# A change to a kernel

A Trainium2 kernel in raw Bass. Each change is traced through the code before it is run; then its result is given, and at the end why.

## The inputs

From the reference program:

~~~python
kernel_name = 'mk_conv_preact_d4_conv_nchw256_r4_29c0bb'
~~~

The reference program's inputs, by name, type and shape:

~~~text
x: float32 [16, 64, 16, 16]
L0_conv_od1_ca: float32 [16, 64]
L0_conv_od1_fs: float32 [64, 16]
L0_conv_od1_fc: float32 [64, 16]
L0_conv_od1_ff: float32 [64, 16]
L0_conv_od1_fw: float32 [64, 16]
L0_conv_od1_sp: float32 [1, 64, 3, 3]
L0_conv_od1_W: float32 [64, 64]
L0_conv_bn1_g: float32 [64]
L0_conv_bn1_b: float32 [64]
L0_conv_bn1_m: float32 [64]
L0_conv_bn1_v: float32 [64]
L0_conv_od2_ca: float32 [16, 64]
L0_conv_od2_fs: float32 [64, 16]
L0_conv_od2_fc: float32 [64, 16]
L0_conv_od2_ff: float32 [128, 16]
L0_conv_od2_fw: float32 [128, 16]
L0_conv_od2_sp: float32 [1, 64, 3, 3]
L0_conv_od2_W: float32 [128, 64]
L0_conv_bn2_g: float32 [128]
L0_conv_bn2_b: float32 [128]
L0_conv_bn2_m: float32 [128]
L0_conv_bn2_v: float32 [128]
L0_conv_proj_w: float32 [64, 128]
L0_conv_bn3_g: float32 [64]
L0_conv_bn3_b: float32 [64]
L0_conv_bn3_m: float32 [64]
L0_conv_bn3_v: float32 [64]
L0_conv_ca_w1: float32 [4, 64]
L0_conv_ca_w2: float32 [64, 4]
L0_conv_sa_w: float32 [1, 2, 7, 7]
L1_conv_Wk: float32 [64, 64]
L1_conv_bk: float32 [64]
L1_conv_Wq: float32 [64, 64]
L1_conv_bq: float32 [64]
L1_conv_Wv: float32 [64, 64]
L1_conv_bv: float32 [64]
L1_conv_Wr: float32 [64, 64]
L1_conv_br: float32 [64]
L1_conv_w_dw: float32 [64, 2]
L2_conv_W3: float32 [64, 64, 3, 3]
L2_conv_W1: float32 [64, 64]
L2_conv_b: float32 [64, 8]
L3_conv_w_qk: float32 [128, 64]
L3_conv_qk_g: float32 [128]
L3_conv_qk_b: float32 [128]
L3_conv_qk_m: float32 [128]
L3_conv_qk_v: float32 [128]
L3_conv_w_v: float32 [64, 64]
L3_conv_v_g: float32 [64]
L3_conv_v_b: float32 [64]
L3_conv_v_m: float32 [64]
L3_conv_v_v: float32 [64]
L3_conv_w_pe: float32 [64, 1, 5, 5]
L3_conv_pe_g: float32 [64]
L3_conv_pe_b: float32 [64]
L3_conv_pe_m: float32 [64]
L3_conv_pe_v: float32 [64]
L3_conv_w_proj: float32 [64, 64]
L3_conv_pr_g: float32 [64]
L3_conv_pr_b: float32 [64]
L3_conv_pr_m: float32 [64]
L3_conv_pr_v: float32 [64]
~~~

## The kernel

This version passes the check below. Parts that the changes do not touch are left out, as marked.

~~~python
from contextlib import ExitStack
import numpy as np
import concourse.bass as bass
from concourse import mybir
P = 128
C = 64
NB = 16
NP = NB // 2
W = 16
HW = W * W
CH = NP // 2
NG = NP // 2
GB = 2 * NG
NK = HW // P
HEADS = 8
HD = C // HEADS
AREA = 4
AP_ = HW // AREA
NT = NP * AREA
# ... lines 20 to 26 stand in the diff
          ("K7", NK * 2 * HW),
          ("Wk", 128), ("Wq", 128), ("Wv", 128), ("Wr", 128), ("bv_row", 128), ("bq_row", 128), ("w0_row", 128),
          ("w1_row", 128),
          ("W3", 9 * 128), ("Wc", 128),
          ("qW", 128), ("kW", 128), ("vW", 128), ("pW", 128)]
BN1, BN2, BN3, BNQ, BNK, BNV, BNPE, BNPR = range(8)
PE_HALF = 8
NBN = 10
PARAM = [("g", NBN), ("b", NBN), ("m", NBN), ("v", NBN), ("bk", 1), ("br", 1), ("w0", 1), ("hb", 8), ("pe", 25), ("pe4", 10)]
def places(table):
    at, out = 0, {}
    for name, n in table:
        out[name] = (at, at + n)
        at += n
    return out, at
PE_ROWS = 4
KM_ACT = 5
KM_DVE = HEADS - KM_ACT
STEPS_MORE = 9
DVE_TAPS = [(dy, dx) for dy in range(PE_ROWS, 5) for dx in range(5)]
ND = len(DVE_TAPS)
def level_step(jj, s):
    return jj if s == 0 else 2 + 2 * jj + s - 1
CHAIN = ([("norm", 0)] + [(n, 0) for n in ("ctx", "gate", "taps", "conv", "sum", "spread")] + [("y1",)]
         + [(n, 1) for n in ("ctx", "gate", "taps", "conv", "sum", "spread")]
         + [("y2", 0), ("y2", 1), ("y3", 0), ("y3", 1), ("mlp1",), ("mlp2",), ("h4T", 0), ("h4T", 1), ("conv7",),
            ("add", 0), ("add", 1)]
         + [("norm", 1), ("in1", 0), ("in1", 1), ("pyramid",), ("levels", 0), ("levels", 1), ("levels_T", 0),
            ("levels_T", 1), ("scores1", 0), ("scores1", 1), ("mix", 0), ("mix", 1), ("out1", 0), ("out1", 1)]
         + [("norm", 2), ("het", 0), ("het", 1)])
LAG = 2
SCHEDULE = []
for n in range(len(CHAIN) + LAG):
# ... lines 60 to 66 left out
rest = [(*step, 1) for step in CHAIN[CHAIN.index(("het", 0)) - LAG:CHAIN.index(("het", 0))]]
# ... lines 68 to 77 left out
def program(nc, x_in, const_in, shift_in, weight_in, param_in, out):
# ... lines 79 to 85 left out
    const_at, const_n = places(CONST)
    weight_at, weight_n = places(WEIGHT)
    param_at, param_n = places(PARAM)
    with ExitStack() as ctx:
        def sb(name, cols, dt=F32):
            return ctx.enter_context(nc.sbuf_tensor(name, [P, cols], dt))[:, :]
        def sem(name):
            return ctx.enter_context(nc.semaphore(name))
# ... lines 94 to 97 left out
        const = sb("const", const_n)
        weight = sb("weight", weight_n)
        param = sb("param", param_n)
        shift = sb("shift", NK * 324, BF16).rearrange("p (k y x) -> p k y x", k=NK, y=18)
        def cst(name):
            return const[:, const_at[name][0]:const_at[name][1]]
        def wt(name):
            return weight[:, weight_at[name][0]:weight_at[name][1]]
        def par(name):
            return param[:, param_at[name][0]:param_at[name][1]]
        ident = cst("ident")
        K7 = wt("K7").rearrange("p (k c n) -> p k c n", k=NK, c=2)
        lap = [None, cst("lap1").rearrange("p (k n) -> p k n", k=NK), cst("lap2").rearrange("p (k n) -> p k n", k=NK)]
# ... lines 111 to 120 left out
        bn_s, bn_t, bn_ve = sm(NBN), sm(NBN), sm(NBN)
# ... lines 122 to 167 left out
                             for i in range(a, b)] for a, b in ((0, 2), (2, 5)))
        used[0] += 5 * HW
        assert used[0] <= AREA_COLS // 2
        taps3 = [[sb(f"taps3_{i}{g}", 3 * taps_n, BF16) for g in range(2)] for i in range(2)]
        used[0] = 0
        xn1 = pairs()
        xT = tokens_of_pairs()
        lT = [xT] + [tokens_of_pairs() for _ in range(2)]
        ek = pairs()
        ekT = tokens_of_pairs()
        vT = pairs(HW, "p (t k c) -> p t k c", k=NK)
        qT = pairs(HW, "p (t k c) -> p t k c", k=NK)
        q1 = xn1
        e_l = [pairs(), pairs(), ek]
        e_lT = [tokens_of_pairs() for _ in range(3)]
        att = pairs(384, "p (t s c) -> p t s c", s=3)
        ctxT = pairs(128)
        mix, mix2 = e_l[0], e_l[1]
        wr_s = sb("wr_s", 128)
        used[0] = 0
        xn3 = take(NP * HW).rearrange("p (t n) -> p t n", t=NP)
        qb = take(NT * 128).rearrange("p (t b n) -> p t b n", t=NT, b=2)
        k3 = take(2 * 512).rearrange("p (s n) -> p s n", s=2)
        km = take(2 * 8 * 512).rearrange("p (s t h m) -> p s t h m", s=2, t=8, h=HEADS)
        va = take(NT * 144).rearrange("p (t b h e) -> p t b h e", t=NT, b=2, h=HEADS, e=9)
        NE = 4
        s_sub = take(NE * 512).rearrange("p (r n) -> p r n", r=NE)
        e3 = take(NE * 512).rearrange("p (r n) -> p r n", r=NE)
        e3T = take(NE * 512).rearrange("p (r n) -> p r n", r=NE)
        ob = take(8 * 128).rearrange("p (t b c) -> p t b c", t=8, b=2)
        acc, opp, yout = (xn_pad.rearrange("p t y x -> p (t y x)")[:, a * HW:b * HW].rearrange("p (s n) -> p s n", n=HW)
                          for a, b in ((0, 4), (4, 6), (6, 10)))
# ... lines 200 to 207 stand in the diff
                 "xmean_ready y1_mm h1_ready y2_mm h2_ready y3_mm h3_ready max_ready mean_ready mlp1_mm mlp1_ready "
                 "mlp2_mm cag_ready h4_ready h4T_mm sT_part sT_ready conv7_mm map3_ready map3_mm  "
                 "k_mm  kbias_ready ek_ready ekT_mm ekT_ready xT_mm xT_ready vT_mm vT_ready qT_mm ql_ready "
                 " qsub_ready qexp_ready   qsm_ready q_mm q_ready "
                 "lT_mm lT_ready l_mm  a_mm amask_ready ctxT_ready "
                 "amax_ready arec_ready att_ready cw_mm mix_ready y1out_mm  "
                 "het_mm q3_mm q3_ready k3_mm k3_ready km_act km_dve  v3_mm v3_ready twice_ready va_mm va_ready pe_mm acc_start acc_step "
                 "s_mm smax_ready ssub_ready e3_ready e3T_mm e3T_ready o_mm orec_ready ob_ready oT_mm opp_ready "
                 "y3out_mm xt_ready yout_ready dve_small").split()
        S = {n: sem(n) for n in names}
        (half_ready, bn_ve_ready, bn_pow_ready, bias_ready, bn_ready, row_ready, zero_ready, zero3_ready, diag_ready, pe4_ready, hetw_ready,
         xmean_ready, y1_mm, h1_ready, y2_mm, h2_ready, y3_mm, h3_ready, max_ready, mean_ready, mlp1_mm, mlp1_ready,
         mlp2_mm, cag_ready, h4_ready, h4T_mm, sT_part, sT_ready, conv7_mm, map3_ready, map3_mm,
         k_mm, kbias_ready, ek_ready, ekT_mm, ekT_ready, xT_mm, xT_ready, vT_mm, vT_ready, qT_mm, ql_ready,
         qsub_ready, qexp_ready, qsm_ready, q_mm, q_ready,
         lT_mm, lT_ready, l_mm, a_mm, amask_ready, ctxT_ready,
         amax_ready, arec_ready, att_ready, cw_mm, mix_ready, y1out_mm,
         het_mm, q3_mm, q3_ready, k3_mm, k3_ready, km_act, km_dve, v3_mm, v3_ready, twice_ready, va_mm, va_ready, pe_mm, acc_start, acc_step,
         s_mm, smax_ready, ssub_ready, e3_ready, e3T_mm, e3T_ready, o_mm, orec_ready, ob_ready, oT_mm, opp_ready,
         y3out_mm, xt_ready, yout_ready, dve_small) = (S[n] for n in names)
        (ctx_mm, ctx_ready, gate_mm, gate_ready, dyn_ready, taps_mm, split_ready, conv_mm, conv_ready, sum_mm, map_ready,
         map_mm, xs_ready) = ([sem(f"{n}{i + 1}") for i in range(2)] for n in (
             "ctx_mm", "ctx_ready", "gate_mm", "gate_ready", "dyn_ready", "taps_mm", "split_ready", "conv_mm",
             "conv_ready", "sum_mm", "map_ready", "map_mm", "xs_ready"))
        lbias_ready, el_ready, elT_mm, elT_ready = ([sem(f"{n}_{g}") for g in range(2)] for n in (
            "lbias_ready", "el_ready", "elT_mm", "elT_ready"))
        x_ready = [sem(f"x{l}_ready") for l in range(1, 4)]
        gn_mv, gn_avg, gn_var, gn_pow, gn_coef, xn_ready = (
            [sem(f"{n}_{g}") for g in range(2)] for n in ("gn_mv", "gn_avg", "gn_var", "gn_pow", "gn_coef", "xn_ready"))
        ring = {"bulk": [0, 1, 2, 3, 4, 5], "small": [6, 7]}
        claimed = {"bulk": 0, "small": 0}
        reader = {}
        where = {}
        def claim(pe, key, sem_of_reader, value, kind="bulk"):
            n = ring[kind][claimed[kind] % len(ring[kind])]
            claimed[kind] += 1
            if n in reader:
                pe.wait_ge(*reader[n])
            reader[n] = (sem_of_reader, value)
            where[key] = n
            return n
        block = ctx.enter_context(nc.Block())
        @block.tensor
        def _(pe):
            mm, tr = nc.tensor.matmul, nc.tensor.transpose
# ... lines 253 to 259 stand in the diff
            conv_in = [(xn0, ctx1, xmean, "ca1", "gates1", 4), (h1, ctx2, hsum1, "ca2", "gates2", 6)]
            def context(i, g):
                _, _, ctx_src, ca, _, _ = conv_in[i]
                if i == 0:
                    pe.wait_ge(xmean_ready, g + 1)
                    pe.wait_ge(w_early, 16)
                else:
                    pe.wait_ge(h1_ready, NG * (g + 1))
                n = claim(pe, ("ctx", i, g), ctx_ready[i], g + 1, "small")
                mm(bank(n, 0, NG)[0:32, :], wt(ca), ctx_src[:, NG * g:NG * (g + 1)], start=True, stop=True)\
                    .then_inc(ctx_mm[i], 1)
            def gates(i, g):
                _, ctx_, _, _, gates_w, n_gates = conv_in[i]
                pe.wait_ge(ctx_ready[i], g + 1)
                n = claim(pe, ("gate", i, g), gate_ready[i], g + 1, "small")
                for k in range(n_gates):
                    last = mm(bank(n, k * NG, (k + 1) * NG), wt(gates_w)[0:32, k * 128:(k + 1) * 128],
                              ctx_[0:32, NG * g:NG * (g + 1)], start=True, stop=True)
                last.then_inc(gate_mm[i], 1)
            def tap_sums(i, g):
                src = conv_in[i][0]
                pe.wait_ge(dyn_ready[i], 3 * g + 1)
                pe.wait_ge(*((xn_ready[g], NG), (h1_ready, NG * (g + 1)))[i])
                n = claim(pe, ("taps", i, g), split_ready[i], 3 * g + 3)
                for k in range(NK):
                    for tt in range(NG):
                        at = (k * NG + tt) * 18
                        last = mm(bank(n, at, at + 18), src[:, NG * g + tt, k * 128:(k + 1) * 128],
                                  wsps[i][:, NG * g + tt, :], start=True, stop=True)
                last.then_inc(taps_mm[i], 1)
            def shift_taps(i, g):
                pe.wait_ge(split_ready[i], 3 * g + 3)
                if i == 0:
                    pe.wait_ge(shift_loaded, 16)
                n = claim(pe, ("conv", i, g), conv_ready[i], g + 1)
                t3 = taps3[i][g].rearrange("p (k t i) -> p k t i", k=NK, t=9)
                for k in range(NK):
                    for tap in range(9):
                        dy, dx = tap // 3, tap % 3
                        last = mm(bank(n, 0, HW)[0:3 * GB, :], t3[:, k, tap, :],
                                  shift[:, k, dy:dy + W, dx:dx + W], start=(k == 0 and tap == 0),
                                  stop=(k == NK - 1 and tap == 8))
# ... lines 302 to 307 stand in the diff
            def spread_map(i, jj, g, map_mm_, reader_):
                j = 2 * g + jj
                n = claim(pe, ("map", i, j), reader_, j + 1)
                for q in range(2):
                    tt = 2 * jj + q
                    last = mm(bank(n, q * HW, (q + 1) * HW), cst("spread")[0:GB, tt * 128:(tt + 1) * 128],
                              gate_map[i][g][0:GB, :], start=True, stop=True)
                last.then_inc(map_mm_, 1)
            def spread(i, g):
                pe.wait_ge(map_ready[i], g + 1)
                for jj in range(2):
                    spread_map(i, jj, g, map_mm[i], xs_ready[i])
            def y1(g):
                for j in (2 * g, 2 * g + 1):
                    pe.wait_ge(xs_ready[0], j + 1)
                    n = claim(pe, ("y1", j), h1_ready, 2 * j + 2)
                    for q in range(2):
                        t = 2 * j + q
                        last = mm(bank(n, q * HW, (q + 1) * HW), wd1[:, t, :], xs0[:, t, :], start=True, stop=True)
                    last.then_inc(y1_mm, 1)
            def y2(jj, g):
                j = 2 * g + jj
                pe.wait_ge(xs_ready[1], j + 1)
                for t in (2 * j, 2 * j + 1):
                    for b in range(2):
                        n = claim(pe, ("y2", t, b), h2_ready, 2 * t + b + 1)
                        half = slice(64 * b, 64 * b + 64)
                        mm(bank(n, 0, HW), wd2[half, t, :], hs1[half, t, :], start=True, stop=True).then_inc(y2_mm, 1)
            def y3(jj, g):
                j = 2 * g + jj
                for t in (2 * j, 2 * j + 1):
                    pe.wait_ge(h2_ready, 2 * t + 2)
                    n = claim(pe, ("y3", t), h3_ready, t + 1)
# ... lines 341 to 355 left out
            def tokens4(jj, g):
                j = 2 * g + jj
                n = claim(pe, ("h4T", j), sT_part, 2 * j + 2)
                for q in range(2):
                    t = 2 * j + q
                    pe.wait_ge(h4_ready, t + 1)
                    for k in range(NK):
                        at = (q * NK + k) * 128
                        last = tr(bank(n, at, at + 128), h4[:, t, k * 128:(k + 1) * 128], ident)
                last.then_inc(h4T_mm, 1)
            def conv7(g):
                pe.wait_ge(sT_ready, g + 1)
                pe.wait_ge(w_late, 16)
# ... lines 369 to 377 left out
            def in1(jj, g):
# ... lines 379 to 382 left out
                for q, t in enumerate(ts):
                    for k in range(NK):
                        at = (q * NK + k) * 128
                        last = tr(bank(n, at, at + 128), xn1[:, t, k * 128:(k + 1) * 128], ident)
# ... lines 387 to 398 left out
            def pyramid(g):
                pe.wait_ge(xT_ready, 2 * g + 2)
                for s in (1, 2):
                    for jn in range(NK):
                        step = (g * 2 + s - 1) * NK + jn
                        n = claim(pe, ("lT", step), lT_ready, step + 1)
# ... lines 405 to 409 left out
            def level_back(j, s):
                g = j // 2
                pe.wait_ge(lT_ready, (g * 2 + s) * NK)
                step = j * 2 + s - 1
                n = claim(pe, ("l", step), el_ready[g], 2 * level_step(j % 2, s) + 2)
                for q in range(2):
                    for k in range(NK):
                        at = (q * NK + k) * 128
                        last = tr(bank(n, at, at + 128), lT[s][:, k, 2 * j + q, :], ident)
                last.then_inc(l_mm, 1)
            def exp_T(j, s):
                g = j // 2
                step = level_step(j % 2, s)
                pe.wait_ge(el_ready[g], 2 * step + 2)
                n = claim(pe, ("elT", g, step), elT_ready[g], step + 1)
                for q in range(2):
                    for k in range(NK):
                        at = (q * NK + k) * 128
                        last = tr(bank(n, at, at + 128), e_l[s][:, 2 * j + q, k * 128:(k + 1) * 128], ident)
                last.then_inc(elT_mm[g], 1)
            def keys_T(j):
                pe.wait_ge(ek_ready, 2 * j + 2)
                n = claim(pe, ("ekT", j), ekT_ready, j + 1)
                for q in range(2):
                    for k in range(NK):
                        at = (q * NK + k) * 128
                        last = tr(bank(n, at, at + 128), ek[:, 2 * j + q, k * 128:(k + 1) * 128], ident)
# ... lines 437 to 455 left out
            def queries(j):
                pe.wait_ge(qsm_ready, j + 1)
                n = claim(pe, ("q", j), q_ready, j + 1)
                for q in range(2):
                    for k in range(NK):
                        at = (q * NK + k) * 128
                        last = tr(bank(n, at, at + 128), qT[:, 2 * j + q, k, :], ident)
# ... lines 463 to 515 left out
            def block3_v(t, kind):
# ... lines 517 to 519 left out
                for a in range(AREA):
                    last = tr(bank(n, a * 128, (a + 1) * 128), v_twice[:, (4 * t + a) % 8, :, :].rearrange("p r m -> p (r m)"),
                              ident)
# ... lines 523 to 543 left out
            def probs_T(u):
                pe.wait_ge(e3_ready, u + 1)
                n = claim(pe, ("e3T", u), e3T_ready, u + 1, "T")
                for hp in range(HEADS // 2):
                    last = tr(bank(n, hp * 128, (hp + 1) * 128), e3[:, u % NE, hp * 128:(hp + 1) * 128], ident)
# ... lines 549 to 565 left out
            def back3(t):
                pe.wait_ge(ob_ready, 2 * t + 2)
                n = claim(pe, ("oT", t), opp_ready, t + 1, "M")
                for a in range(AREA):
                    last = mm(bank(n, a * AP_, (a + 1) * AP_), ob[:, (4 * t + a) % 8, :, :].rearrange("p b c -> p (b c)"),
                              cst("fold"), start=True, stop=True)
# ... lines 572 to 580 left out
            for u in range(NT + STEPS_MORE):
# ... lines 582 to 588 left out
                if j + 1 < CH and r in (0, 2, 4):
# ... lines 590 to 592 left out
                if r == 6 and j + 1 < CH:
                    block3_v(2 * (j + 1), "M")
                if u == 1 or (r == 0 and 1 <= j < CH):
                    block3_v(2 * j + 1, "pos")
                if j < CH and 2 <= r < 7:
# ... lines 598 to 605 left out
        def _(dve):
# ... lines 607 to 609 left out
            def step(ins):
                small_n[0] += 1
                ins.then_inc(dve_small, 1)
                dve.wait_ge(dve_small, small_n[0])
# ... lines 614 to 627 left out
            def gn_variance(l, g):
# ... lines 629 to 633 left out
                step(v.tensor_tensor(gn_d[l][:, c], mv[l][:, c, 0], avg[:, :, 0], ALU.subtract))
                step(v.tensor_tensor(gn_d2[l][:, c], gn_d[l][:, c], gn_d[l][:, c], ALU.mult))
                v.scalar_tensor_tensor(out=gn_ve[l][:, c], in0=gn_d2[l][:, c], scalar=GN_EPS, in1=avg[:, :, 1],
                                       op0=ALU.add, op1=ALU.add).then_inc(gn_var[g], 1)
            def gn_coefs(l, g):
                dve.wait_ge(gn_pow[g], l + 1)
                n = where[("gn", l, g)]
                avg = bank(n, 0, 8).rearrange("p (t s) -> p t s", t=4)
                c = slice(4 * g, 4 * g + 4)
                v.scalar_tensor_tensor(out=gn_nb[l][:, c], in0=avg[:, :, 0], scalar=-1.0, in1=gn_rs[l][:, c],
                                       op0=ALU.mult, op1=ALU.mult).then_inc(gn_coef[g], 1)
            def gn_apply(l, t, dst):
                dve.wait_ge(gn_coef[t // NG], l + 1)
                src = X[:, t, :]
                if len(dst.shape) == 3:
                    src = src.rearrange("p (y x) -> p y x", y=W)
                v.tensor_scalar(dst, src, gn_rs[l][:, t:t + 1], gn_nb[l][:, t:t + 1], ALU.mult, ALU.add)\
                    .then_inc(xn_ready[t // NG], 1)
            dve.wait_ge(param_loaded, 16)
            v.tensor_scalar(bn_ve, par("v"), 1e-5, None, ALU.add).then_inc(bn_ve_ready, 1)
            def later_norm(l, g, dst):
                gn_variance(l, g)
                gn_coefs(l, g)
                for t in range(NG * g, NG * (g + 1)):
                    gn_apply(l, t, dst(t))
            def norm(l, g):
                if l == 0:
                    for t in range(NG * g, NG * (g + 1)):
                        gn_stats(0, t, x_loaded[t // 2], 16)
                    gn_aggr(0, g)
                    gn_variance(0, g)
                    gn_coefs(0, g)
                    c = slice(NG * g, NG * (g + 1))
# ... lines 667 to 677 stand in the diff
                    dve.wait_ge(zero_ready, 1)
                    later_norm(2, g, lambda t: xn_pad[:, t, 1:17, 1:17])
                else:
                    dve.wait_ge(y1out_mm, NP)
                    later_norm(3, g, lambda t: xn3[:, t, :])
            def context(i, g):
                dve.wait_ge(ctx_mm[i], g + 1)
# ... lines 685 to 692 stand in the diff
                                gate[:, 0, c].unsqueeze(2).broadcast_to([P, NG, 18]), ALU.mult)\
                    .then_inc(dyn_ready[i], 1)
                v.tensor_tensor((wd1, wd2)[i][:, c, :], wt(("W1", "W2")[i]).unsqueeze(1).broadcast_to([P, NG, 128]),
                                gate[:, 1, c].unsqueeze(2).broadcast_to([P, NG, 128]), ALU.mult)\
                    .then_inc(dyn_ready[i], 1)
                m = i + 1
                afw, sa = ((afw1, sa1), (afw2, sa2))[i]
                step(v.tensor_tensor(afw[:, :, c], gate[:, 2:2 + m, c], gate[:, 2 + m:2 + 2 * m, c], ALU.mult))
                bn = (BN1, BN2)[i]
                v.tensor_scalar(sa[:, :, c], afw[:, :, c], bn_s[:, bn:bn + 1], None, ALU.mult)\
                    .then_inc(dyn_ready[i], 1)
            def split_taps(i, g):
                dve.wait_ge(taps_mm[i], g + 1)
                n = where[("taps", i, g)]
                T = bank(n, 0, taps_n).rearrange("p (k i t) -> p k i t", k=NK, i=GB)
                parts = taps3[i][g].rearrange("p (k t s i) -> p s k i t", k=NK, t=9, s=3)
                rest = taps_rest[i][g].rearrange("p (k i t) -> p k i t", k=NK, i=GB)
                v.tensor_copy(parts[:, 0, :, :, :], T).then_inc(split_ready[i], 1)
                dve.wait_ge(split_ready[i], 3 * g + 1)
                step(v.tensor_tensor(rest, T, parts[:, 0, :, :, :], ALU.subtract))
                v.tensor_copy(parts[:, 1, :, :, :], rest).then_inc(split_ready[i], 1)
                dve.wait_ge(split_ready[i], 3 * g + 2)
                v.tensor_tensor(parts[:, 2, :, :, :], rest, parts[:, 1, :, :, :], ALU.subtract)\
                    .then_inc(split_ready[i], 1)
            def map_input(i, g):
                xsrc, xdst = ((xn0, xs0), (h1, hs1))[i]
                for j in (2 * g, 2 * g + 1):
                    c = slice(2 * j, 2 * j + 2)
                    dve.wait_ge(map_mm[i], j + 1)
                    dve.wait_ge(*((xn_ready[g], 2 * (j % 2) + 2), (h1_ready, 2 * j + 2))[i])
                    v.tensor_tensor(xdst[:, c, :].rearrange("p t n -> p (t n)"),
                                    xsrc[:, c, :].rearrange("p t n -> p (t n)"),
# ... lines 725 to 730 stand in the diff
                step(v.tensor_tensor(W3, W3, cst("het").unsqueeze(1).broadcast_to([P, 9, 128]), ALU.mult))
                step(v.tensor_scalar(cst("het"), cst("het"), -1.0, 1.0, ALU.mult, ALU.add))
                step(v.tensor_tensor(wt("Wc"), wt("Wc"), cst("het"), ALU.mult))
                v.tensor_tensor(W3[:, 4, :], W3[:, 4, :], wt("Wc"), ALU.add).then_inc(hetw_ready, 1)
            def pool_max(jj, g):
                j = 2 * g + jj
                dve.wait_ge(h3_ready, 2 * j + 2)
                v.tensor_reduce(pooled[:, 1, 2 * j:2 * j + 2], h3[:, 2 * j:2 * j + 2, :], X_AXIS, ALU.max)\
                    .then_inc(max_ready, 1)
            def channel_mlp1(g):
                c = slice(NG * g, NG * (g + 1))
                dve.wait_ge(h3_ready, NG * (g + 1))
                v.tensor_scalar(pooled[:, 0, c], hsum3[:, c], 1.0 / HW, None, ALU.mult).then_inc(mean_ready, 1)
                dve.wait_ge(mlp1_mm, g + 1)
                v.tensor_scalar(mlp_r[0:8, :, c], bank(where[("mlp1", g)], 0, 2 * NG)[0:8, :].rearrange("p (s t) -> p s t", s=2),
                                0.0, None, ALU.max).then_inc(mlp1_ready, 1)
                dve.wait_ge(mlp1_ready, 2 * g + 1)
                v.tensor_tensor(mlp_s[0:8, c], mlp_r[0:8, 0, c], mlp_r[0:8, 1, c], ALU.add).then_inc(mlp1_ready, 1)
            def tokens4(jj, g):
                j = 2 * g + jj
                dve.wait_ge(cag_ready, g + 1)
                for t in (2 * j, 2 * j + 1):
                    v.tensor_scalar(h4[:, t, :], h3[:, t, :], cag[:, t:t + 1], None, ALU.mult).then_inc(h4_ready, 1)
                dve.wait_ge(h4T_mm, j + 1)
                src = bank(where[("h4T", j)]).rearrange("p (q k b c) -> p q k b c", q=2, k=NK, b=2)
                for ch, op in ((0, ALU.add), (1, ALU.max)):
                    for q in range(2):
                        t = 2 * j + q
                        last = v.tensor_reduce(sT[:, ch, :, 2 * t:2 * t + 2], src[:, q, :, :, :], X_AXIS, op)
                    last.then_inc(sT_part, 1)
            def mean4(g):
                dve.wait_ge(sT_part, 4 * (g + 1))
                own_images = sT[:, 0, :, GB * g:GB * (g + 1)]
                v.tensor_scalar(own_images, own_images, 1.0 / C, None, ALU.mult).then_inc(sT_ready, 1)
            def add0(jj, g):
# ... lines 766 to 768 left out
                step(v.tensor_tensor(x_add[:, c, :].rearrange("p t n -> p (t n)"),
                                     h4[:, c, :].rearrange("p t n -> p (t n)"), bank(where[("map", 2, j)]), ALU.mult))
# ... lines 771 to 775 left out
            def keys_max(j):
                dve.wait_ge(k_mm, j + 1)
                c = slice(2 * j, 2 * j + 2)
                step(v.tensor_reduce(kmax[:, c], bank(where[("k", j)]).rearrange("p (t n) -> p t n", t=2), X_AXIS, ALU.max))
                step(v.tensor_scalar(kmax[:, c], kmax[:, c], par("bk"), None, ALU.add))
                v.tensor_scalar(kbias[:, c], kmax[:, c], -1.0, par("bk"), ALU.mult, ALU.add).then_inc(kbias_ready, 1)
            def level_max(j, s):
# ... lines 783 to 790 left out
                step(v.tensor_reduce(lmax[s][:, c], src, X_AXIS, ALU.max))
                v.tensor_scalar(lbias[s][:, c], lmax[s][:, c], -1.0, None, ALU.mult).then_inc(lbias_ready[j // 2], 1)
# ... lines 793 to 801 left out
            def queries_sub(j):
                dve.wait_ge(ql_ready, j + 1)
                c = slice(8 * j, 8 * j + 8)
                step(v.tensor_reduce(qmax[:, c], q_view(j), X_AXIS, ALU.max))
                v.tensor_tensor(q_view(j), q_view(j), qmax[:, c].unsqueeze(2).broadcast_to([P, 8, C]), ALU.subtract)\
                    .then_inc(qsub_ready, 1)
            def queries_norm(j):
                dve.wait_ge(qexp_ready, j + 1)
                c = slice(8 * j, 8 * j + 8)
                step(v.tensor_reduce(qsum[:, c], q_view(j), X_AXIS, ALU.add))
                step(v.reciprocal(qrec[:, c], qsum[:, c]))
                v.tensor_tensor(q_view(j), q_view(j), qrec[:, c].unsqueeze(2).broadcast_to([P, 8, C]), ALU.mult)\
                    .then_inc(qsm_ready, 1)
            def scores_in(t):
                dve.wait_ge(a_mm, t + 1)
                n = where[("a", t)]
                v.tensor_tensor(att[:, t, :, :], bank(n, 0, 384).rearrange("p (s c) -> p s c", s=3),
                                cst("apart").unsqueeze(1).broadcast_to([P, 3, 128]), ALU.add).then_inc(amask_ready, 1)
                v.tensor_tensor(ctxT[:, t, :], bank(n, 384, 512), cst("own"), ALU.mult).then_inc(ctxT_ready, 1)
                dve.wait_ge(amask_ready, t + 1)
                v.tensor_reduce(amax[:, t, :], att[:, t, :, :], X_AXIS, ALU.max).then_inc(amax_ready, 1)
                step(v.reciprocal(lrec[:, t, :], lsum[:, t, :]))
                dve.wait_ge(amax_ready, t + 1)
                v.scalar_tensor_tensor(out=abias[:, t, :], in0=amax[:, t, :], scalar=-1.0, in1=lrec[:, t, :],
                                       op0=ALU.mult, op1=ALU.mult).then_inc(arec_ready, 1)
            def mixing(j):
# ... lines 828 to 834 left out
                for t in ts:
                    at[t] = mark(v.tensor_scalar(mix[:, t, 0:128], att[:, t, 0, :], arec[:, t, 0:1], None, ALU.mult))
                for s in (1, 2):
                    for t in ts:
                        dve.wait_ge(dve_small, at[t])
                        at[t] = mark(v.scalar_tensor_tensor(out=mix[:, t, 0:128], in0=att[:, t, s, :],
                                                            scalar=arec[:, t, s:s + 1], in1=mix[:, t, 0:128],
                                                            op0=ALU.mult, op1=ALU.add))
                for t in ts:
                    dve.wait_ge(dve_small, at[t])
                    at[t] = mark(v.tensor_tensor(mix[:, t, 0:128], mix[:, t, 0:128], wt("w1_row"), ALU.mult))
                dve.wait_ge(dve_small, krecs)
                for t in ts:
                    dve.wait_ge(cw_mm, t + 1)
                    dve.wait_ge(dve_small, at[t])
                    v.scalar_tensor_tensor(out=mix2[:, t, 0:128], in0=bank(where[("cw", t)], 0, 128),
                                           scalar=krec[:, t:t + 1], in1=mix[:, t, 0:128],
                                           op0=ALU.mult, op1=ALU.add).then_inc(mix_ready, 1)
# ... lines 853 to 898 left out
            def masked_keys(j, h):
# ... lines 900 to 902 left out
                v.tensor_scalar(km[:, j % 2, :, h, :], k3[:, j % 2, :].rearrange("p (t m) -> p t m", t=8),
                                cst("headmask")[:, h:h + 1], None, ALU.mult).then_inc(km_dve, 1)
# ... lines 905 to 913 left out
            def tap(t, i):
# ... lines 915 to 928 left out
                v.scalar_tensor_tensor(out=a, in0=win, scalar=pe_w[:, 5 * PE_ROWS + i:5 * PE_ROWS + i + 1], in1=prev,
                                       op0=ALU.mult, op1=ALU.add).then_inc(done_sem, 1)
# ... lines 931 to 934 left out
            def softmax_in(u):
# ... lines 936 to 939 left out
                v.tensor_tensor(s_sub[:, u % NE, :].rearrange("p (h m) -> p h m", h=HEADS), src,
                                smax[:, u, :].unsqueeze(2).broadcast_to([P, HEADS, AP_]), ALU.subtract)\
                    .then_inc(ssub_ready, 1)
            def normalise(t):
# ... lines 944 to 951 left out
                for b in range(2):
                    half = slice(64 * b, 64 * b + 64)
                    v.tensor_tensor(ob[half, at:at + AREA, b, :].rearrange("p a (h d) -> p a h d", h=HEADS),
                                    src[half, :, :, 0:8],
                                    orec[half, own_tiles, :].unsqueeze(3).broadcast_to([64, AREA, HEADS, HD]),
                                    ALU.mult).then_inc(ob_ready, 1)
            def add_pos(t):
# ... lines 959 to 962 left out
                v.scalar_tensor_tensor(out=opp[:, t % 2, :], in0=bank(where[("oT", t)], 0, HW), scalar=bn_t[:, BNPE:BNPE + 1],
                                       in1=acc[:, t % 4, :], op0=ALU.add, op1=ALU.add).then_inc(opp_ready, 1)
            def add_out3(t):
# ... lines 966 to 969 left out
                v.scalar_tensor_tensor(out=yout[:, t % 4, :], in0=bank(where[("y3out", t)], 0, HW),
                                       scalar=bn_s[:, BNPR:BNPR + 1], in1=X[:, t, :], op0=ALU.mult, op1=ALU.add)\
# ... lines 972 to 975 left out
            for u in range(NT + STEPS_MORE):
# ... lines 977 to 979 left out
                for at, taps in ((7, (0,)), (8, (1,)), (9, (2, 3)), (10, (4,))):
                    if u >= at and (u - at) % 8 == 0 and (u - at) // 8 < CH:
# ... lines 982 to 988 left out
                if r == 7 and j + 1 < CH:
                    values_in(2 * (j + 1))
                if r == 1 and 1 <= j < CH:
                    values_in(2 * j + 1)
                if j + 1 < CH and 3 <= r < 3 + KM_DVE:
# ... lines 994 to 1003 left out
        def _(act):
# ... lines 1005 to 1019 left out
            def silu1(g):
                act.wait_ge(dyn_ready[0], 3 * (g + 1))
                for t in range(NG * g, NG * (g + 1)):
                    act.wait_ge(y1_mm, t // 2 + 1)
                    q = t % 2
                    a.activation(h1[:, t, :], bank(where[("y1", t // 2)], q * HW, (q + 1) * HW), ACT.Silu,
                                 scale=sa1[:, 0, t:t + 1], bias=bn_t[:, BN1:BN1 + 1], accum_out=hsum1[:, t:t + 1])\
                        .then_inc(h1_ready, 1)
            def silu2(jj, g):
                act.wait_ge(dyn_ready[1], 3 * (g + 1))
                for t in (4 * g + 2 * jj, 4 * g + 2 * jj + 1):
                    for b in range(2):
                        act.wait_ge(y2_mm, 2 * t + b + 1)
                        a.activation(h2[:, t, b, :], bank(where[("y2", t, b)], 0, HW), ACT.Silu,
                                     scale=sa2[:, b, t:t + 1], bias=bn_t[:, BN2:BN2 + 1]).then_inc(h2_ready, 1)
            def silu3(jj, g):
                for t in (4 * g + 2 * jj, 4 * g + 2 * jj + 1):
                    act.wait_ge(y3_mm, t + 1)
                    a.activation(h3[:, t, :], bank(where[("y3", t)], 0, HW), ACT.Silu, scale=bn_s[:, BN3:BN3 + 1],
                                 bias=bn_t[:, BN3:BN3 + 1], accum_out=hsum3[:, t:t + 1]).then_inc(h3_ready, 1)
# ... lines 1040 to 1053 left out
            def copy_T(key, mm_sem, step, j, dst, ready):
                act.wait_ge(mm_sem, step + 1)
                a.activation(dst[:, :, 2 * j:2 * j + 2, :].rearrange("p k t c -> p t k c"),
                             bank(where[(*key, step)]).rearrange("p (t k c) -> p t k c", t=2, k=NK), ACT.Copy)\
# ... lines 1058 to 1070 left out
            def pyramid_out(g):
                for s in (1, 2):
                    for jn in range(NK):
                        step = (g * 2 + s - 1) * NK + jn
                        act.wait_ge(lT_mm, step + 1)
                        a.activation(lT[s][:, jn, 4 * g:4 * g + 4, :], bank(where[("lT", step)]).rearrange("p (t c) -> p t c", t=4),
# ... lines 1077 to 1091 left out
            def levels_out(j, l):
                g, step = j // 2, level_step(j % 2, l)
                copy_T(("elT", g), elT_mm[g], step, j, e_lT[l], elT_ready[g])
# ... lines 1095 to 1120 left out
            def block3_q(j):
# ... lines 1122 to 1125 left out
                for b in range(2):
                    half = slice(64 * b, 64 * b + 64)
                    a.activation(qb[half, 8 * j:8 * j + 8, b, :], src[half, :, :], ACT.Identity,
                                 scale=bn_s[half, BNQ:BNQ + 1], bias=bn_t[half, BNQ:BNQ + 1]).then_inc(q3_ready, 1)
            def block3_k(j):
                act.wait_ge(k3_mm, j + 1)
                a.activation(k3[:, j % 2, :], bank(where[("k3", j)]), ACT.Identity,
                             scale=bn_s[:, BNK:BNK + 1], bias=bn_t[:, BNK:BNK + 1]).then_inc(k3_ready, 1)
            def block3_v(j):
                act.wait_ge(v3_mm, j + 1)
                a.activation(v_pad[:, 2 * j:2 * j + 2, 2:18, 2:18],
                             bank(where[("v3", j)]).rearrange("p (t y x) -> p t y x", t=2, y=W), ACT.Identity,
                             scale=bn_s[:, BNV:BNV + 1], bias=bn_t[:, BNV:BNV + 1]).then_inc(v3_ready, 1)
# ... lines 1139 to 1154 left out
            def shifted_input(t):
                act.wait_ge(xn_ready[t // NG], 3 * NG + t % NG + 1)
                a.activation(X[:, t, :], X[:, t, :], ACT.Identity, bias=bn_t[:, BNPR:BNPR + 1]).then_inc(xt_ready, 1)
# ... lines 1158 to 1162 left out
            for u in range(NT + 3):
                j, r = divmod(u, 8)
                if u >= 3:
                    probs_out(u - 3)
                if u < NT:
                    exp3(u)
                if j + 1 < CH:
                    if r == 0:
                        block3_q(j + 1)
                    if r == 2:
                        block3_k(j + 1)
                    if r == 4:
                        block3_v(j + 1)
                    for h in {3: (0, 1), 4: (2,), 5: (3,), 6: (4,)}.get(r, ()):
                        masked_keys(j + 1, h)
                if u % 4 == 1 and u // 4 < NP:
                    shifted_input(u // 4)
        @block.gpsimd
        def _(pool):
            g_ = nc.gpsimd
            g_.memset(half_neg, -0.5).then_inc(half_ready, 1)
            def gn_power(l, g):
                pool.wait_ge(gn_var[g], l + 1)
                c = slice(4 * g, 4 * g + 4)
                g_.tensor_tensor(gn_rs[l][:, c], gn_ve[l][:, c], half_neg[:, 0:4], ALU.pow).then_inc(gn_pow[g], 1)
            pool.wait_ge(half_ready, 1)
            gn_power(0, 0)
            pool.wait_ge(bn_ve_ready, 1)
            g_.tensor_tensor(bn_ve, bn_ve, half_neg, ALU.pow).then_inc(bn_pow_ready, 1)
            gn_power(0, 1)
            g_.memset(xn_pad.rearrange("p t y x -> p (t y x)"), 0.0).then_inc(zero_ready, 1)
            g_.memset(v_pad.rearrange("p t y x -> p (t y x)"), 0.0).then_inc(zero3_ready, 1)
# ... lines 1195 to 1200 stand in the diff
                    .then_inc(pe4_ready, 1)
                pool.wait_ge(pe4_ready, h + 1)
                g_.tensor_tensor(w4[:, h, :, :], cst("eye4").unsqueeze(1).broadcast_to([P, 5, 32]),
                                 pe4_w[:, c].unsqueeze(2).broadcast_to([P, 5, 32]), ALU.mult).then_inc(diag_ready, 1)
            for name, *at in SCHEDULE:
                if name == "norm" and at[0] in (1, 2):
                    gn_power(*at)
            pool.wait_ge(x_ready[1], NP)
            g_.memset(qb.rearrange("p t b n -> p (t b n)"), 0.0).then_inc(zero3_ready, 1)
            g_.memset(va.rearrange("p t b h e -> p (t b h e)"), 0.0).then_inc(zero3_ready, 1)
            g_.memset(ob.rearrange("p t b c -> p (t b c)"), 0.0).then_inc(zero3_ready, 1)
            for hh in range(2):
                pool.wait_ge(zero3_ready, 4 + hh)
                half = slice(64 * hh, 64 * hh + 64)
                ones = va[half, :, :, :, :].rearrange("p t b (g h) e -> p (t b g) h e", h=2)
                g_.memset(ones[:, :, hh, 8], 1.0).then_inc(zero3_ready, 1)
            pool.wait_ge(zero3_ready, 6)
            gn_power(3, 0)
            for j in range(CH):
                if j == 1:
                    gn_power(3, 1)
                pool.wait_ge(v3_ready, j + 1)
                if j:
                    pool.wait_ge(va_mm, 2 * j)
                for t in (2 * j, 2 * j + 1):
                    at = 4 * (t % 2)
                    for r in range(2):
                        g_.tensor_copy(v_twice[:, at:at + 4, r, :].rearrange("p t (y x) -> p t y x", y=4),
                                       v_pad[:, t, 2:18, 2:18].rearrange("p (t y) x -> p t y x", t=4))\
# ... lines 1230 to 1243 stand in the diff
                if j >= 2:
                    sp.wait_ge(pe_mm, j - 1)
                for c in range(4):
                    for s in range(PE_ROWS):
                        sp.dma_start(v4[32 * s:32 * s + 32, j % 2, c, :, :, :],
                                     v_pad[32 * c:32 * c + 32, 2 * j:2 * j + 2, s:s + W, :]).then_inc(v4_ready[j % 2], 16)
            sp.wait_ge(x_ready[1], NP)
            shifted_values(0)
            shifted_values(1)
            for t in range(NP):
                if t % 2 == 1 and t // 2 + 2 < CH:
                    shifted_values(t // 2 + 2)
                sp.wait_ge(yout_ready, t + 1)
                sp.dma_start(out_dram[:, t, :], yout[:, t % 4, :]).then_inc(stored[t % 4], 16)
            for r in range(4):
                sp.wait_ge(stored[r], 16 * NP // 4)
def two(w):
    k, m = w.shape
    out = np.zeros((2 * k, 2 * m), np.float32)
    out[:k, :m] = w
    out[k:, m:] = w
    return out
def pack(table, parts):
    at, n = places(table)
    out = np.zeros((P, n), np.float32)
    for name, (a, b) in at.items():
        w = np.asarray(parts[name])
        assert w.shape[1] == b - a, name
        out[:w.shape[0], a:b] = w
    return out
def constants():
    i = np.arange(P)
    same_group = (i[:, None] // 2 == i[None] // 2) * 0.5
    own = (i[:, None] // C == i[None] // C) * 1.0
# ... lines 1278 to 1296 left out
    const = pack(CONST, {
        "ident": np.eye(P), "pairavg": same_group, "own": own, "apart": (1.0 - own) * MASKED,
        "fold": np.concatenate([np.eye(64)] * 2), "lap1": chunks(np.eye(HW) - b1), "lap2": chunks(b1 - b2),
        "headmask": (i[:, None] % C // HD == np.arange(HEADS)[None]) * 1.0, "het": het * own,
# ... lines 1301 to 1303 left out
    return const, chunks(pad.reshape(HW, -1) * BF16_ONE).astype(np.uint16)
def layout(i):
# ... lines 1306 to 1323 left out
    weight = pack(WEIGHT, {
        "ca1": two(i[o1 + "ca"].T), "gates1": np.concatenate([two(i[o1 + k].T) for k in ("fs", "fc", "ff", "fw")], 1),
        "sp1": two(i[o1 + "sp"][0].reshape(C, 9)), "W1": two(i[o1 + "W"].T),
        "ca2": two(i[o2 + "ca"].T), "gates2": np.concatenate(gates2, 1),
        "sp2": two(i[o2 + "sp"][0].reshape(C, 9)), "W2": np.tile(i[o2 + "W"].T, (2, 1)),
# ... lines 1329 to 1342 left out
    param = pack(PARAM, {
# ... lines 1344 to 1347 left out
    return weight, param
def kernel(**inputs):
# ... lines 1350 to 1352 left out
    const, shift = constants()
    weight, param = layout(i)
    arrays = {"x": np.ascontiguousarray(i["x"]), "const_in": const, "shift_in": shift, "weight_in": weight,
              "param_in": param}
# ... lines 1357 to 1363 left out
~~~

## The check

Each version is built for the chip and then run in the instruction-level simulator with its race detector on. The run must end, and the outputs must be finite and agree with the reference within bounds. A version can fail by a data race, a semaphore race, a deadlock, NaN or inf, wrong values, a read of memory that it has not written, or a refusal by the build. The simulator fills memory that was never written with NaN and refuses most reads of bytes that still belong to an earlier tile.

## Change 1, to the kernel above

~~~diff
--- before.py
+++ after.py
@@ -20,7 +20,7 @@
 MASKED = -1e30
 BF16_ONE = 0x3F80
 GN_EPS = 1e-5
-CONST = [("ident", 128), ("pairavg", 128), ("own", 128), ("apart", 128), ("fold", 64), ("lap1", 2 * HW),
+CONST = [("pairavg", 128), ("ident", 128), ("own", 128), ("apart", 128), ("fold", 64), ("lap1", 2 * HW),
          ("lap2", 2 * HW), ("headmask", HEADS), ("het", 128), ("spread", NG * 128), ("sumparts", GB), ("eye4", 32)]
 WEIGHT = [("ca1", 32), ("gates1", 4 * 128), ("sp1", 18), ("W1", 128),
           ("ca2", 32), ("gates2", 6 * 128), ("sp2", 18), ("W2", 128), ("proj", 64), ("caw1", 8), ("caw2", 128),
@@ -200,8 +200,8 @@
         v4 = take(2 * 4 * 2 * 320).rearrange("p (s c t y x) -> p s c t y x", s=2, c=4, t=2, y=16)
         v_twice = take(8 * 2 * AP_).rearrange("p (t r m) -> p t r m", t=8, r=2)
         x_loaded = [sem(f"x_loaded{j}") for j in range(CH)]
-        const_loaded, param_loaded, w_early, w_late, shift_loaded = (
-            sem(n) for n in ("const_loaded", "param_loaded", "w_early", "w_late", "shift_loaded"))
+        pairavg_loaded, const_loaded, param_loaded, w_early, w_late, shift_loaded = (
+            sem(n) for n in ("pairavg_loaded", "const_loaded", "param_loaded", "w_early", "w_late", "shift_loaded"))
         stored = [sem(f"stored{r}") for r in range(4)]
         v4_ready = [sem(f"v4_ready{r}") for r in range(2)]
         names = ("half_ready bn_ve_ready bn_pow_ready bias_ready bn_ready row_ready  zero_ready zero3_ready diag_ready pe4_ready hetw_ready "
@@ -253,7 +253,7 @@
             def group_means(l, g):
                 pe.wait_ge(gn_mv[g], NG * (l + 1))
                 if l == 0:
-                    pe.wait_ge(const_loaded, 16)
+                    pe.wait_ge(pairavg_loaded, 16)
                 n = claim(pe, ("gn", l, g), gn_coef[g], l + 1, "small")
                 mm(bank(n, 0, 8), cst("pairavg"), mv[l][:, 4 * g:4 * g + 4, :].rearrange("p t s -> p (t s)"),
                    start=True, stop=True).then_inc(gn_avg[g], 1)
@@ -302,6 +302,8 @@
                 last.then_inc(conv_mm[i], 1)
             def sum_parts(i, g):
                 pe.wait_ge(conv_ready[i], g + 1)
+                if i == 0:
+                    pe.wait_ge(const_loaded, 16)
                 n = claim(pe, ("sum", i, g), map_ready[i], g + 1, "small")
                 mm(bank(n, 0, HW)[0:GB, :], cst("sumparts")[0:3 * GB, :], conv24[i][g][0:3 * GB, :],
                    start=True, stop=True).then_inc(sum_mm[i], 1)
@@ -667,11 +669,6 @@
                     v.tensor_tensor(xmean[:, c], gn_d[0][:, c], gn_rs[0][:, c], ALU.mult).then_inc(xmean_ready, 1)
                     for t in range(NG * g, NG * (g + 1)):
                         gn_apply(0, t, xn0[:, t, :])
-                    if g == 0:
-                        dve.wait_ge(bn_pow_ready, 1)
-                        step(v.tensor_tensor(bn_s, par("g"), bn_ve, ALU.mult))
-                        step(v.tensor_tensor(bn_t, par("m"), bn_s, ALU.mult))
-                        v.tensor_tensor(bn_t, par("b"), bn_t, ALU.subtract).then_inc(bn_ready, 1)
                 elif l == 1:
                     later_norm(1, g, lambda t: xn1[:, t, :])
                 elif l == 2:
@@ -685,8 +682,13 @@
                 v.tensor_scalar((ctx1, ctx2)[i][0:32, NG * g:NG * (g + 1)], bank(where[("ctx", i, g)], 0, NG)[0:32, :],
                                 (1.0, 1.0 / HW)[i], 0.0, ALU.mult, ALU.max).then_inc(ctx_ready[i], 1)
             def gates(i, g):
+                if i == 0 and g == 0:
+                    dve.wait_ge(bn_pow_ready, 1)
+                    step(v.tensor_tensor(bn_s, par("g"), bn_ve, ALU.mult))
+                    step(v.tensor_tensor(bn_t, par("m"), bn_s, ALU.mult))
+                    v.tensor_tensor(bn_t, par("b"), bn_t, ALU.subtract).then_inc(bn_ready, 1)
+                    dve.wait_ge(bn_ready, 1)
                 dve.wait_ge(gate_ready[i], g + 1)
-                dve.wait_ge(bn_ready, 1)
                 gate = (gate1, gate2)[i]
                 c = slice(NG * g, NG * (g + 1))
                 v.tensor_tensor(wsps[i][:, c, :], wt(("sp1", "sp2")[i]).unsqueeze(1).broadcast_to([P, NG, 18]),
@@ -725,6 +727,7 @@
                                     bank(where[("map", i, j)]), ALU.mult).then_inc(xs_ready[i], 1)
             def later_weights():
                 dve.wait_ge(w_late, 16)
+                dve.wait_ge(const_loaded, 16)
                 v.tensor_tensor(w0br, par("w0"), par("br"), ALU.mult).then_inc(bias_ready, 1)
                 v.tensor_reduce(hb_sum, par("hb"), X_AXIS, ALU.add).then_inc(bias_ready, 1)
                 v.tensor_tensor(wr_s, wt("Wr"), wt("w0_row"), ALU.mult).then_inc(row_ready, 1)
@@ -1195,6 +1198,7 @@
             pool.wait_ge(bn_ready, 1)
             g_.tensor_scalar(pe_w, par("pe"), bn_s[:, BNPE:BNPE + 1], None, ALU.mult).then_inc(diag_ready, 1)
             pool.wait_ge(diag_ready, 1)
+            pool.wait_ge(const_loaded, 16)
             for h in range(2):
                 c = slice(5 * h, 5 * h + 5)
                 g_.tensor_scalar(pe4_w[:, c], par("pe4")[:, c], bn_s[:, PE_HALF + h:PE_HALF + h + 1], None, ALU.mult)\
@@ -1230,14 +1234,19 @@
                             .then_inc(twice_ready, 1)
         @block.sync
         def _(sp):
-            for j in range(CH):
+            def load_x(j):
                 sp.dma_start(X[:, 2 * j:2 * j + 2, :], x_dram[:, 2 * j:2 * j + 2, :]).then_inc(x_loaded[j], 16)
-                if j == 0:
-                    sp.dma_start(param, param_in).then_inc(param_loaded, 16)
-            sp.dma_start(const, const_in).then_inc(const_loaded, 16)
+            load_x(0)
+            sp.dma_start(param, param_in).then_inc(param_loaded, 16)
+            load_x(1)
+            head = const_at["pairavg"][1]
+            sp.dma_start(const[:, 0:head], const_in[:, 0:head]).then_inc(pairavg_loaded, 16)
             cut = weight_at["K7"][0]
             sp.dma_start(weight[:, 0:cut], weight_in[:, 0:cut]).then_inc(w_early, 16)
+            load_x(2)
+            load_x(3)
             sp.dma_start(shift.rearrange("p k y x -> p (k y x)"), shift_in.bitcast(BF16)).then_inc(shift_loaded, 16)
+            sp.dma_start(const[:, head:const_n], const_in[:, head:const_n]).then_inc(const_loaded, 16)
             sp.dma_start(weight[:, cut:weight_n], weight_in[:, cut:weight_n]).then_inc(w_late, 16)
             def shifted_values(j):
                 sp.wait_ge(v3_ready, j + 1)
~~~

### Trace

1. The hunks, in order.
   - `CONST` puts `pairavg` at columns 0:128 and `ident` at 128:256.
   - A semaphore `pairavg_loaded` is added.
   - `group_means` (PE) waits on it instead of `const_loaded`.
   - `sum_parts` (PE) gains a wait on `const_loaded` for i == 0.
   - `norm` (DVE) loses the block that writes `bn_s`, `bn_t` and increments `bn_ready`.
   - `gates` (DVE) gains that block at i == 0, g == 0 and keeps the `bn_ready` wait only there.
   - `later_weights` (DVE) gains a wait on `const_loaded`.
   - Pool gains the same wait before the `eye4` loop.
   - SP reorders its loads and splits `const` in two at `head`.

2. Layout. `head = const_at["pairavg"][1]` is 0 + 128 = 128. The first DMA covers columns 0:128, exactly `pairavg`; the second covers 128:const_n. Together they cover every column once. Could a reader or the host depend on the old position of `ident`? `cst("ident")` goes through `const_at`, and `pack` writes `out[:w.shape[0], a:b]` by name from the same table. Both sides move together, and the total width is unchanged.

3. DMA operands. `const_in[:, 0:head]` has the form of `weight_in[:, 0:cut]`. Each row run is 512 bytes of fp32 at offset 0, and the second part starts at byte 512. There are 128 partitions and few descriptors. Each of `pairavg_loaded` and `const_loaded` is incremented by one DMA by 16 and waited on at 16, so no two transfers share a semaphore. The Trainium skill (DMA: Bandwidth & Descriptors) states that only the full 16 means all data landed, and that DMAs on one queue are not ordered at completion. Every reader is therefore checked here for its own chain to the right semaphore.

4. First reader: PE `group_means`. With l == 0 both g = 0 and g = 1 wait `pairavg_loaded` >= 16 and read only `cst("pairavg")`, columns 0:128. Later l follow on the same engine. Closed.

5. PE reads of the rest. The early chain is norm, ctx, gate, taps, conv, sum, spread.
   - `context` reads `wt(ca)` after `w_early`; `gates` reads `wt(gates_w)`.
   - `tap_sums` reads `xn0` and `wsps`; `shift_taps` reads `taps3` and `shift`, the latter after `shift_loaded`.
   - The first non-`pairavg` read is `cst("sumparts")` in `sum_parts(0, 0)`, and the new wait stands before it.
   - `spread`, the `ident` transposes, `lap1`, `lap2` and `fold` come later in PE program order.

   Could group 1 reach a const read earlier? `LAG = 2` with `for n in range(len(CHAIN) + LAG)` makes one group trail. The loop body is left out, but any `sum_parts(0, g)` waits, and `spread(i, g)` needs `map_ready` from a sum of that group. Closed.

6. DVE reads of const. `later_weights` both reads and writes `cst("het")`; its explicit wait comes before both. Elsewhere DVE reads `apart` and `own` in `scores_in` after `a_mm`, and `headmask` in `masked_keys`. `a_mm` comes from PE matmuls long after `sum_parts(0, 0)`, so the order carries from `const_loaded` through PE. Does the in-place `het` write meet an unfinished DMA? The wait rules that out.

7. Pool. `cst("eye4")` previously followed `bn_ready`, whose chain ran back through `gn_coef` and PE's old wait on all of const. That chain now carries only `pairavg`. `pool.wait_ge(const_loaded, 16)` stands before the loop, so `eye4` is covered. `par("pe")` and `par("pe4")` follow `bn_ready`, after DVE's `dve.wait_ge(param_loaded, 16)`. Closed.

8. ACT. `masked_keys` on ACT belongs to block 3. Its body is left out, but ACT has by then waited on `y1_mm`, `y2_mm` and later PE results, all after `sum_parts(0, 0)` on PE. `headmask` is ordered.

9. The moved block: is there a deadlock? DVE in `gates(0, 0)` waits `bn_pow_ready`. Pool reaches it after `half_ready`, `gn_power(0, 0)` (needs `gn_var[0]` = 1, from DVE's `norm(0, 0)`, earlier) and `bn_ve_ready` (DVE, at the start). Pool's `bn_ready` wait comes after that increment, so there is no cycle. Pool's `gn_power(0, 1)` also stands before the `bn_ready` wait. If DVE's `norm(0, 1)` precedes `gates(0, 0)`, its `gn_pow[1]` still arrives. Pool's `gn_power(1, ...)` follows `bn_ready`, and level 1 norms come far after `gates(0, 0)` on DVE.

10. Could ACT hold up `gates(0, 0)`? The block runs before `dve.wait_ge(gate_ready[i], g + 1)`. If a left-out ACT line waits `bn_ready` before producing `gate_ready`, DVE increments `bn_ready` first. What DVE needs before that comes from PE (`gn_avg`, `ctx_mm`), Pool and DMA; the printed `gn_*` and `context` lines name no ACT producer.

11. Data order inside the block. `step` after `bn_s` and after the first `bn_t` write waits on `dve_small`, so both reads are ordered. The last write increments `bn_ready`, and `dve.wait_ge(bn_ready, 1)` follows at once. `small_n` is a running count at emission, so moving two steps shifts numbers consistently; `mark` is first printed in use in `mixing`, long after.

12. Dropping the wait for other `gates` calls: `gates(0, 1)`, `gates(1, 0)` and `gates(1, 1)` read `bn_s` in the `sa` line later on the same queue, after the wait in `gates(0, 0)`. Is `gates(0, 0)` first? The visible `CHAIN` gives norm and then gate for the same g, and the pool code runs `gn_power(0, 0)` before `gn_power(0, 1)`, so group 0 leads. ACT's `silu1` reads `bn_t` after `dyn_ready[0]` >= 3(g+1). The third increment is on the `sa` instruction, issued after DVE's `bn_ready` wait, so `bn_t` is ordered for ACT too.

13. x loads. `gn_stats(0, t, x_loaded[t // 2], 16)` takes groups 0 and 1 from semaphores 0, 1 and 2, 3. Only the issue order changed, and each j is still loaded once. SP has no wait among these loads, so none can stall on compute.

14. Semaphore budget. The names give 89, the paired and triple lists 49, the loads and stores 15 before the change. That is 153, then 154, below the 256 on the core, of which some are reserved.

15. Weighing. No break in an order was found. The riskiest new access is Pool's read of `eye4`, closed by `pool.wait_ge(const_loaded, 16)`; next is `sumparts` on PE, closed by the new wait in `sum_parts`. The remaining doubt is left-out ACT or schedule lines. The forecast is a pass.

Verdict before the run: it passes the check (chance of passing: 93 in 100).

### Result

The version passed the check.

## Why change 1 passed

A near version failed with a data race:

~~~text
RaceCondition: Single-core race (core 0)
READ(const) without proper synchronization with prior op WRITE(const) that updates const_loaded to 16, but this READ only waited on const_loaded >= 0. The prior op is SDMA packets on HWDGE queue of SP (qSPDynamicHW) engines 0,1,2,3,4,5,6,7,8,9,10,11,12,13,14,15 (#8 on engine 0).
Prior Instruction I-3530 :  SP DMACopy out=[dt.float32@const_set+128:[[2288, 128], [1, 2160]]] in=[dt.float32@const_in_set+128:[[2288, 128], [1, 2160]]] queue=qSPDynamicHW mode=Copy oob_is_err=True cce_op=AluOpType.bypass single_packet=False ant_dge_precooked=True  update:S[const_loaded]+=16
[cut]
~~~

From that version to this one:

~~~diff
--- before.py
+++ after.py
@@ -1199,4 +1199,5 @@
             g_.tensor_scalar(pe_w, par("pe"), bn_s[:, BNPE:BNPE + 1], None, ALU.mult).then_inc(diag_ready, 1)
             pool.wait_ge(diag_ready, 1)
+            pool.wait_ge(const_loaded, 16)
             for h in range(2):
                 c = slice(5 * h, 5 * h + 5)
~~~

The place most likely to break is Pool's read of `cst("eye4")`. Change 1 lets `group_means` wait only for `pairavg_loaded`. Pool's chain back through `bn_ready` therefore no longer covers the rest of `const`. Before the change that chain did, because PE waited for `const_loaded`, then the one semaphore for the whole buffer.

The passing version puts `pool.wait_ge(const_loaded, 16)` ahead of the loop holding the `eye4` read. The near version lacks exactly that line. Its message names the DMA that writes `const` from column 128, 2160 of 2288 columns: the second part, with `head` = 128. It says the read "only waited on const_loaded >= 0". The reading instruction is not printed; the one-line difference makes it likely the `w4` product that reads `eye4`.

The rule: a read must be ordered after the completion of the DMA that writes its bytes. The message states it as checked, and the Trainium skill's DMA page adds that only the full 16 means all data landed and that DMAs on one queue do not order each other.

Other printed readers are covered: `sum_parts` waits on PE for i == 0, `later_weights` waits on DVE, and `group_means` reads only columns 0:128.

The trace in hindsight. The forecast was right. Step 7 decided it: it saw that the old chain now carries only `pairavg` and named the Pool wait that restores cover, which the near version's race confirms. Recounted: 128 + 2160 = 2288 columns, and 89 + 49 + 15 = 153 semaphores, then 154, over printed names. Steps 5, 8, 10 and 12 rested partly on left-out lines: the schedule loop, the rest of PE's readers and ACT's bodies. The pass settles those doubts for the simulator, not the chip.

To carry over. When one load is split and an early wait narrowed to the first part's semaphore, list every engine that reads the second part and check that each has an ordered path from the second semaphore, including engines that had it only through another engine's chain.
